# A change to a kernel

A Trainium2 kernel in Tile for eight cores. Each change is traced through the code before it is run; then its result is given, and at the end why.

## The inputs

From the reference program:

~~~python
kernel_name = 'mk_xattn_seq_d2_seqx_r8_f164f6'
~~~

The reference program's inputs, by name, type and shape, before any split over the cores:

~~~text
x: bfloat16 [8, 256, 160]
ctx_768: bfloat16 [8, 512, 96]
L0_xattn_n1_g: bfloat16 [160]
L0_xattn_n1_b: bfloat16 [160]
L0_xattn_q1: bfloat16 [160, 160]
L0_xattn_k1: bfloat16 [160, 160]
L0_xattn_v1: bfloat16 [160, 160]
L0_xattn_o1_w: bfloat16 [160, 160]
L0_xattn_o1_b: bfloat16 [160]
L0_xattn_n2_g: bfloat16 [160]
L0_xattn_n2_b: bfloat16 [160]
L0_xattn_q2: bfloat16 [160, 160]
L0_xattn_k2: bfloat16 [96, 160]
L0_xattn_v2: bfloat16 [96, 160]
L0_xattn_o2_w: bfloat16 [160, 160]
L0_xattn_o2_b: bfloat16 [160]
L0_xattn_n3_g: bfloat16 [160]
L0_xattn_n3_b: bfloat16 [160]
L0_xattn_ff_w1: bfloat16 [160, 1280]
L0_xattn_ff_b1: bfloat16 [1280]
L0_xattn_ff_w2: bfloat16 [640, 160]
L0_xattn_ff_b2: bfloat16 [160]
L1_xattn_Wq: bfloat16 [160, 160]
L1_xattn_Wk: bfloat16 [96, 160]
L1_xattn_Wv: bfloat16 [96, 160]
L1_xattn_Wq_ca: bfloat16 [4, 160]
L1_xattn_Wk_ca: bfloat16 [96, 160]
L1_xattn_Wv_ca: bfloat16 [96, 160]
L1_xattn_Wout: bfloat16 [160, 160]
L1_xattn_b_out: bfloat16 [160]
~~~

## The kernel

This version passes the check below.

~~~python
from concourse import mybir
import concourse.bass as bass
BF = mybir.dt.bfloat16
F32 = mybir.dt.float32
I32 = mybir.dt.int32
ACTF = mybir.ActivationFunctionType
ALU = mybir.AluOpType
AX = mybir.AxisListType
ET = mybir.EngineType
def input_shard_spec():
    b = ("core_a", "core_b", "hbm")
    return {"x": (b, None, None), "ctx_768": (b, None, None)}
def kernel(tc, ins, outs):
    nc = tc.nc
    out = outs[0]
    L0 = lambda n: ins["L0_xattn_" + n]
    L1 = lambda n: ins["L1_xattn_" + n]
    S8 = 8.0 ** -0.5
    S20 = 20.0 ** -0.5
    G = nc.gpsimd
    V = nc.vector
    A = nc.scalar
    with (
        tc.tile_pool(name="sb", bufs=1) as sb,
        tc.tile_pool(name="pp", bufs=4) as pp,
        tc.psum_pool(name="ps", bufs=1) as psp,
    ):
        def T(name, shape, dt=BF):
            return sb.tile(shape, dt, name=name)
        cnt = [0, 0]
        def PB(bank, shape, dt=F32):
            cnt[0] += 1
            return psp.tile(shape, dt, name="b%d_%d" % (bank, cnt[0]), offset=2048 * bank)
        def MS(shape, dt=F32):
            return PB(7, shape, dt)
        def AV(shape=(128, 512), dt=F32):
            return PB(6, list(shape), dt)
        def SC():
            cnt[1] ^= 1
            return PB(3 - 3 * cnt[1], [128, 3, 512])
        def mm(o, l, r, start=True, stop=True, **kw):
            nc.tensor.matmul(o, l, r, start=start, stop=stop, **kw)
        with tc.manual_schedule(engines={ET.PE, ET.DVE, ET.Activation, ET.Pool}):
            def wload(name, src, bias=None):
                t = T(name, [81 if bias is not None else 80, 2, src.shape[1]])
                SP.dma_start(out=t[0:80], in_=src.rearrange("(k p) n -> p k n", p=80))
                if bias is not None:
                    SP.dma_start(out=t[80:81, 1, :], in_=bias.rearrange("(o n) -> o n", o=1))
                return t
            def gbload(n):
                t = T(n + "gb_b", [80, 2, 2])
                with nc.allow_non_contiguous_dma(reason="tiny"):
                    SP.dma_start(out=t[:, 0, :], in_=L0(n + "_g").rearrange("(k p) -> p k", p=80))
                    SP.dma_start(out=t[:, 1, :], in_=L0(n + "_b").rearrange("(k p) -> p k", p=80))
                return t, T(n + "gb", [80, 2, 2], F32)
            def load(name, src):
                t = T(name, list(src.shape))
                SP.dma_start(out=t[:], in_=src[:, :])
                return t
            SP = nc.sync
            x = T("x", [128, 2, 160])
            SP.dma_start(out=x[:], in_=ins["x"][0].rearrange("(p h) d -> p h d", h=2))
            ctx = T("ctx", [128, 4, 96])
            A.dma_start(out=ctx[:], in_=ins["ctx_768"][0].rearrange("(p t) d -> p t d", t=4))
            k2 = T("k2", [96, 160])
            A.dma_start(out=k2[:], in_=L0("k2")[:, :])
            q1 = wload("q1", L0("q1"))
            gb1b, gb1 = gbload("n1")
            k1 = wload("k1", L0("k1"))
            v1 = wload("v1", L0("v1"))
            v2 = load("v2", L0("v2"))
            o1 = wload("o1", L0("o1_w"), L0("o1_b"))
            gb2b, gb2 = gbload("n2")
            q2 = wload("q2", L0("q2"))
            wk = load("wk", L1("Wk"))
            wv = load("wv", L1("Wv"))
            wq = wload("wq", L1("Wq"))
            ca = T("ca", [4, 96])
            SP.dma_start(out=ca[:], in_=ins["ctx_768"][0, 508:512, :])
            wqca = load("wqca", L1("Wq_ca"))
            wkca = load("wkca", L1("Wk_ca"))
            wvca = load("wvca", L1("Wv_ca"))
            wo = wload("wo", L1("Wout"), L1("b_out"))
            o2 = wload("o2", L0("o2_w"), L0("o2_b"))
            gb3b, gb3 = gbload("n3")
            w1 = wload("w1", L0("ff_w1"), L0("ff_b1"))
            w2 = T("w2", [128, 5, 160])
            SP.dma_start(out=w2[:], in_=L0("ff_w2").rearrange("(k p) n -> p k n", p=128))
            b2z = T("b2z", [81, 160])
            nhalf = T("nhalf", [128, 1], F32)
            V.memset(nhalf[:], -0.5)
            warm = T("warm", [128, 1], F32)
            A.activation(warm[:], nhalf[:], ACTF.Exp)
            pid = T("pidx", [128, 1], I32)
            G.iota(pid[:], pattern=[[0, 1]], base=0, channel_multiplier=1)
            lid = T("lidx", [128, 4], I32)
            G.iota(lid[:], pattern=[[1, 4]], base=0, channel_multiplier=0)
            ident = T("ident", [128, 128])
            G.memset(ident[:], 0.0)
            G.affine_select(out=ident[:], in_=ident[:], compare_op=ALU.not_equal, fill=1.0, base=0,
                            pattern=[[-1, 128]], channel_multiplier=1)
            pl = T("plh", [128, 1], I32)
            V.tensor_scalar(pl[:], pid[:], 31, 3, ALU.bitwise_and, ALU.logical_shift_right)
            plf = T("plf", [128, 1], F32)
            V.tensor_copy(plf[:], pl[:])
            mask = T("mask", [128, 4], F32)
            V.tensor_scalar(mask[:], lid[:], plf[:, 0:1], None, ALU.is_equal)
            def ln_stats(xin, n):
                st = T("st" + n, [128, 6], F32)
                mv = T("mv" + n, [128, 2], F32)
                rs = T("rs" + n, [128, 1], F32)
                V.bn_stats(st[:], xin)
                V.bn_aggr(mv[:], st[:])
                V.tensor_scalar(rs[:], mv[:, 1:2], 1e-5, None, ALU.add)
                G.tensor_tensor(rs[:], rs[:], nhalf[:], ALU.pow)
                return mv, rs
            def ln_norm(xin, n, mv, rs):
                xn = T("xn" + n, [128, 160])
                V.tensor_scalar(xn[:], xin, mv[:, 0:1], rs[:, 0:1], ALU.subtract, ALU.mult)
                return xn
            def transp80(src, pt, ident_n=128):
                for k in range(2):
                    nc.tensor.transpose(pt[:, k, :], src[:, 80 * k:80 * k + 80], ident[:ident_n, :ident_n])
            def ln_hT(xn, gb, hT, cols, banks):
                if len(banks) == 1:
                    pt = PB(banks[0], [80, 2, 128], BF)
                    ps = [pt[:, 0, :], pt[:, 1, :]]
                else:
                    ps = [PB(bk, [80, 128], BF)[:] for bk in banks]
                for k in range(2):
                    nc.tensor.transpose(ps[k], xn[:, 80 * k:80 * k + 80], ident[:])
                for k in range(2):
                    if k < len(banks) - 1:
                        A.activation(hT[0:80, k, cols], ps[k], ACTF.Identity, bias=gb[:, 1, k:k + 1], scale=gb[:, 0, k:k + 1])
                    else:
                        V.tensor_scalar(hT[0:80, k, cols], ps[k], gb[:, 0, k:k + 1], gb[:, 1, k:k + 1], ALU.mult, ALU.add)
            reps = {}
            def rep(w, name):
                r = T(name, [80, 2, 4, 32])
                G.tensor_copy(r[:], w[0:80, :, None, 128:160].to_broadcast([80, 2, 4, 32]))
                reps[id(w)] = r
            def wblk(w, k, blk):
                if blk == 0:
                    return w[0:80, k, 0:128]
                return reps[id(w)][:, k].rearrange("p a b -> p (a b)")
            def projT(ps, w, blk, hT, cols):
                for k in range(2):
                    mm(ps, wblk(w, k, blk), hT[0:80, k, cols], start=(k == 0), stop=(k == 1))
            def qmask(ps, dst):
                V.tensor_tensor(dst, ps[:, None, :].to_broadcast([128, 4, 128]),
                                mask[:, :, None].to_broadcast([128, 4, 128]), ALU.mult)
            ctxT = T("ctxT", [96, 512])
            kT2 = T("kT2", [128, 2, 512])
            va2 = T("va2", [128, 4, 20, 9])
            V.memset(va2[:, :, :, 8:9], 1.0)
            va1 = T("va1", [128, 2, 20, 9])
            V.memset(va1[:, :, :, 8:9], 1.0)
            va3 = T("va3", [128, 4, 8, 21])
            V.memset(va3[:, :, :, 20:21], 1.0)
            h1T = T("h1T", [80, 2, 256])
            kT1 = T("kT1", [128, 2, 256])
            qm1 = [T("qm1%d" % hf, [128, 2, 4, 128]) for hf in range(2)]
            h0, h1 = slice(0, 128), slice(128, 256)
            pt = PB(0, [96, 512], BF)
            for t in range(4):
                nc.tensor.transpose(pt[:, 128 * t:128 * t + 128], ctx[:, t, :], ident[:])
            A.copy(ctxT[:], pt[:])
            stats = [ln_stats(x[:, hf, :], "1%d" % hf) for hf in range(2)]
            k2r = T("k2r", [96, 4, 32])
            G.tensor_copy(k2r[:], k2[:, None, 128:160].to_broadcast([96, 4, 32]))
            rep(q1, "q1r")
            rep(k1, "k1r")
            xns = [ln_norm(x[:, hf, :], "1%d" % hf, *stats[hf]) for hf in range(2)]
            V.tensor_copy(gb1[:], gb1b[:])
            ln_hT(xns[0], gb1, h1T, h0, (1, 2))
            pk2 = PB(3, [128, 512])
            mm(pk2[:], k2[:, 0:128], ctxT[:])
            ln_hT(xns[1], gb1, h1T, h1, (4, 5))
            pq0, pk0, pq1 = PB(6, [128, 128]), PB(7, [128, 256]), PB(0, [128, 128])
            projT(pq0[:], q1, 0, h1T, h0)
            projT(pk0[:], k1, 0, h1T, slice(0, 256))
            projT(pq1[:], q1, 1, h1T, h0)
            A.copy(kT2[:, 0, :], pk2[:])
            qmask(pq0[:], qm1[0][:, 0])
            A.copy(kT1[:, 0, :], pk0[:])
            qmask(pq1[:], qm1[0][:, 1])
            cnt[1] = 1
            def front():
                ps = MS([128, 256])
                projT(ps[:], k1, 1, h1T, slice(0, 256))
                V.tensor_copy(kT1[:, 1, :], ps[:])
                ps = AV([128, 320])
                for jt in range(2):
                    for k in range(2):
                        mm(ps[:, 160 * jt:160 * jt + 160], h1T[:, k, 128 * jt:128 * jt + 128], v1[0:80, k, :], start=(k == 0), stop=(k == 1))
                V.tensor_copy(va1[:, :, :, 0:8], ps[:].rearrange("p (t h d) -> p t h d", t=2, d=8))
            def rest1():
                for blk in range(2):
                    ps = MS([128, 128])
                    projT(ps[:], q1, blk, h1T, h1)
                    qmask(ps[:], qm1[1][:, blk])
                    yield 1
                ps = MS([128, 512])
                mm(ps[:], k2r[:].rearrange("p a b -> p (a b)"), ctxT[:])
                V.tensor_copy(kT2[:, 1, :], ps[:])
            def values(bank, w, va, d):
                ps = PB(bank, [128, 2, 512])
                for t in range(4):
                    mm(ps[:, t // 2, 160 * (t % 2):160 * (t % 2) + 160], ctxT[:, 128 * t:128 * t + 128], w[:])
                A.copy(va[:, :, :, 0:d].rearrange("p (c t) h d -> p c (t h) d", c=2), ps[:, :, 0:320].rearrange("p c (u d) -> p c u d", d=d))
            class Att:
                def __init__(self, units, smat, avmat, scale, fin, excl=True):
                    self.units, self.smat, self.avmat, self.scale, self.fin = units, smat, avmat, scale, fin
                    self.av, self.first, self.excl = None, True, excl
            tasks = []
            def spawn(gen, at=None, excl=True):
                try:
                    t = [gen, next(gen), at is not None, excl]
                    tasks.insert(len(tasks) if at is None else at, t)
                    return t
                except StopIteration:
                    pass
            def step(t):
                try:
                    t[1] = next(t[0])
                except StopIteration:
                    tasks.remove(t)
            def pull():
                free, ran = True, False
                for i, t in enumerate(list(tasks)):
                    if t[1] > 0:
                        t[1] -= 1
                        if i == 0 and t[1] < 2:
                            free = not t[3]
                    elif free and not ran:
                        step(t)
                        ran = t[3] or not t[2]
            def lazy(gen):
                yield 0
                yield from gen
            def finish(t):
                while t in tasks:
                    step(t)
            def finish_all():
                while tasks:
                    step(tasks[0])
            def groups_of(a):
                gs = [a.units[i:i + 3] for i in range(0, len(a.units), 3)]
                return [Group(a, us, i == len(gs) - 1) for i, us in enumerate(gs)]
            class Group:
                def __init__(self, a, us, last):
                    self.a, self.us, self.last = a, us, last
                def scores(self):
                    self.sc = SC()
                    for s, u in enumerate(self.us):
                        self.a.smat(u, self.sc[:, s, :])
                def consume(self):
                    self.p = pp.tile([128, 3, 512], BF, name="p")
                    m = len(self.us)
                    A.activation(self.p[:, 0:m, :], self.sc[:, 0:m, :], ACTF.Exp, scale=self.a.scale)
                def post(self):
                    a = self.a
                    if a.av is None:
                        a.av = AV([128, 512], F32)
                    for s, u in enumerate(self.us):
                        a.avmat(u, self.p[:, s, :], a)
                    if self.last:
                        spawn(a.fin(a.av), sum(t[2] for t in tasks), a.excl)
            def stream(items, pre=None, hooks={}):
                n = len(items)
                for it in items[0:2]:
                    it.scores()
                if pre:
                    pre()
                for g, it in enumerate(items):
                    it.consume()
                    last = getattr(it, "last", False)
                    if last:
                        it.post()
                    if g + 2 < n:
                        items[g + 2].scores()
                    if not last and not (g + 1 < n and getattr(items[g + 1], "last", False)):
                        pull()
                    if not last:
                        it.post()
                    if g < n - 1 and not (getattr(items[g + 1], "last", False)):
                        pull()
                    if g in hooks:
                        hooks[g]()
            def attn8(qm, kT, va, njt, fin, excl=True):
                units = []
                for kk in range(njt):
                    units += [(rg, kk, rg, 0) for rg in range(4)]
                units += [(4, jt, jt % 4, 1) for jt in range(njt)]
                def smat(u, o):
                    g, jt, rg, blk = u
                    r = slice(32 * rg, 32 * rg + 32)
                    mm(o, kT[r, blk, 128 * jt:128 * jt + 128], qm[r, blk, :, :].rearrange("p a b -> p (a b)"))
                def avmat(u, p, a):
                    g, jt, rg, blk = u
                    for lh in range(4):
                        h = 4 * g + lh
                        mm(a.av[:, 9 * h:9 * h + 9], p[:, 128 * lh:128 * lh + 128], va[:, jt, h, :],
                           start=a.first, stop=True, skip_group_check=True)
                        a.first = False
                return Att(units, smat, avmat, S8, fin, excl)
            RL = T("RL", [128, 104], F32)
            G.memset(RL[:], 1.0)
            rcol = {"10": 0, "11": 20, "20": 40, "21": 60, "30": 80, "ca": 88, "31": 96}
            def norm(av, H, d, n, P=128):
                a3 = av[:P, 0:H * (d + 1)].rearrange("p (h e) -> p h e", e=d + 1)
                rl = RL[:P, rcol[n]:rcol[n] + H]
                V.reciprocal(rl, a3[:, :, d])
                o = T("on" + n, [P, H, d])
                V.tensor_tensor(o[:], a3[:, :, 0:d], rl[:, :, None].to_broadcast([P, H, d]), ALU.mult)
                return o[:].rearrange("p h e -> p (h e)")
            rep(q2, "q2r")
            G.memset(b2z[:], 0.0)
            SP.dma_start(out=b2z[80:81, :], in_=L0("ff_b2").rearrange("(o n) -> o n", o=1))
            def gap20(w, name, rows):
                g = T(name, [rows, 8, 32])
                G.memset(g[:], 0.0)
                G.tensor_copy(g[:, :, 0:20], w[:].rearrange("p (h d) -> p h d", d=20))
                return g[:].rearrange("p h e -> p (h e)")
            kT3 = T("kT3", [128, 2, 512])
            wkg = gap20(wk, "wkg", 96)
            sel = T("sel", [80, 4, 32])
            G.memset(sel[:], 0.0)
            G.affine_select(out=sel[:], in_=sel[:], compare_op=ALU.not_equal, fill=1.0, base=0,
                            pattern=[[-20, 4], [-1, 32]], channel_multiplier=1)
            G.memset(sel[:, :, 20:32], 0.0)
            E = T("E", [96, 2, 128])
            G.memset(E[:], 1.0)
            G.affine_select(out=E[:], in_=E[:], compare_op=ALU.is_ge, fill=0.0, base=0,
                            pattern=[[95, 2], [190, 128]], channel_multiplier=-255)
            G.affine_select(out=E[:], in_=E[:], compare_op=ALU.is_ge, fill=0.0, base=254,
                            pattern=[[-95, 2], [-190, 128]], channel_multiplier=255)
            hmask = T("hmask", [80, 2, 8])
            G.memset(hmask[:], 1.0)
            G.affine_select(out=hmask[:], in_=hmask[:], compare_op=ALU.is_ge, fill=0.0, base=0,
                            pattern=[[80, 2], [-20, 8]], channel_multiplier=1)
            G.affine_select(out=hmask[:], in_=hmask[:], compare_op=ALU.is_ge, fill=0.0, base=19,
                            pattern=[[-80, 2], [20, 8]], channel_multiplier=-1)
            wqg = T("wqg", [128, 2, 8, 32])
            G.memset(wqg[:], 0.0)
            xg = T("xg", [128, 2, 8, 32])
            G.memset(xg[:], 0.0)
            G.memset(xg[:, :, :, 20:21], 1.0)
            qcn = T("qcn", [96, 8, 32])
            qcT = T("qcT", [128, 2, 96])
            wqT = T("wqT", [80, 2, 160])
            kb = T("kb", [80, 2, 8, 4])
            vb = T("vb", [80, 2, 8, 4])
            Mt = T("Mt", [80, 2, 32])
            Nt = T("Nt", [32, 160])
            wqcag = gap20(wqca, "wqcag", 4)
            caT = ctxT[:].rearrange("p (t j) -> p t j", j=128)[:, :, 127]
            oTs = {}
            for n in ("10", "11", "20", "21", "30", "31"):
                oTs[n] = T("oT" + n, [81, 2, 128])
                G.memset(oTs[n][64:81, 1, :], 1.0)
            def otrans(o, n):
                pt = MS([80, 2, 128], BF)
                transp80(o, pt)
                V.tensor_copy(oTs[n][0:80], pt[:])
                return oTs[n]
            def oproj(oT, w, res, xo, bank=7):
                ps = PB(bank, [128, 160])
                mm(ps[:], oT[0:80, 0, :], w[0:80, 0, :], True, False)
                mm(ps[:], oT[0:81, 1, :], w[0:81, 1, :], False, True)
                V.tensor_tensor(xo, ps[:], res, ALU.add)
            def chain(av, n, w, res, xo, gb, gbb, hT, banks, lazily=False):
                if lazily:
                    yield 0
                o = norm(av, 20, 8, n)
                yield 0
                oT = otrans(o, n)
                yield 0
                oproj(oT, w, res, xo)
                mv, rs = ln_stats(xo, n + "n")
                if gbb is not None:
                    V.tensor_copy(gb[:], gbb[:])
                yield 3
                xn = ln_norm(xo, n + "n", mv, rs)
                ln_hT(xn, gb, hT, slice(0, 128), banks)
                yield 0
            x1 = [T("x1%d" % h, [128, 160], F32) for h in range(2)]
            x2 = [T("x2%d" % h, [128, 160], F32) for h in range(2)]
            x3 = [T("x3%d" % h, [128, 160], F32) for h in range(2)]
            h2T = [T("h2T%d" % h, [80, 2, 128]) for h in range(2)]
            qm2 = [T("qm2%d" % h, [128, 2, 4, 128]) for h in range(2)]
            h3T = [T("h3T%d" % h, [81, 2, 128]) for h in range(2)]
            for h in range(2):
                G.memset(h3T[h][64:81, 1, :], 1.0)
            chain1_ready = []
            def chain1(hf):
                def f(av):
                    yield from chain(av, "1%d" % hf, o1, x[:, hf, :], x1[hf][:], gb2, gb2b if hf == 0 else None, h2T[hf], ((7, 2), (7,))[hf], hf == 1)
                    for blk in range(2):
                        ps = MS([128, 128])
                        projT(ps[:], q2, blk, h2T[hf], slice(0, 128))
                        qmask(ps[:], qm2[hf][:, blk])
                        if blk == 0:
                            chain1_ready.append(hf)
                            yield 1
                return f
            def chain2(hf):
                def f(av):
                    yield from chain(av, "2%d" % hf, o2, x1[hf][:], x2[hf][:], gb3, gb3b if hf == 0 else None, h3T[hf], ((7,), (7, 5))[hf])
                return f
            spawn_rest = lambda: (front(), spawn(lazy(rest1())))
            stream([g for hf in range(2) for g in groups_of(attn8(qm1[hf], kT1, va1, 2, chain1(hf)))], pre=spawn_rest)
            cA, cB = [t for t in tasks if t[2]]
            for t in [t for t in tasks if not t[2]]:
                finish(t)
            lo = 3 * cnt[1]
            pks = [PB(lo + 2 * b, [128, 512]) for b in range(2)]
            mm(pks[0][:], wkg[:, 0:128], ctxT[:])
            step(cA)
            A.copy(kT3[:, 0, :], pks[0][:])
            values(3 - lo, wv, va3, 20)
            step(cA)
            mm(pks[1][:], wkg[:, 128:256], ctxT[:])
            A.copy(kT3[:, 1, :], pks[1][:])
            values(lo, v2, va2, 8)
            step(cB)
            cnt[1] ^= 1
            def prepare():
                ps = MS([128, 320])
                for blk in range(2):
                    mm(ps[:, 160 * blk:160 * blk + 160], sel[:].rearrange("p a b -> p (a b)"), wq[:, blk, :])
                V.tensor_copy(wqg[:, :, :, 0:20], ps[:].rearrange("p (b h d) -> p b h d", b=2, d=20))
                yield 0
                ps = MS([96, 256])
                mm(ps[:], ca[:], wqcag)
                V.tensor_scalar(qcn[:].rearrange("p h e -> p (h e)"), ps[:], S20, None, ALU.mult)
                yield 0
                both = MS([80, 512])
                pt = both[:, 0:160].bitcast(BF).rearrange("p (a n) -> p a n", a=2)
                ps = both[:, 160:176].rearrange("p (i k t) -> p i k t", i=2, k=2)
                for a in range(2):
                    for b in range(2):
                        nc.tensor.transpose(pt[:, a, 80 * b:80 * b + 80], wq[:, b, 80 * a:80 * a + 80], ident[:80, :80])
                for i, w in enumerate((wkca, wvca)):
                    for k in range(2):
                        mm(ps[:, i, k, :], w[:, 80 * k:80 * k + 80], caT)
                V.tensor_copy(wqT[:], pt)
                for i, dst in enumerate((kb, vb)):
                    V.tensor_tensor(dst[:], ps[:, i, :, None, :].to_broadcast([80, 2, 8, 4]),
                                    hmask[:, :, :, None].to_broadcast([80, 2, 8, 4]), ALU.mult)
            def token_weights(bank):
                pt, pm, pn = PB(bank, [128, 2, 96], BF), PB(bank + 1, [80, 2, 32]), PB(bank + 2, [32, 160])
                for blk in range(2):
                    nc.tensor.transpose(pt[:, blk, :], qcn[:, 4 * blk:4 * blk + 4, :].rearrange("p h e -> p (h e)"), ident[:96, :96])
                for b in range(2):
                    for a in range(2):
                        mm(pm[:, b, :], wqT[:, a, 80 * b:80 * b + 80], kb[:, a, :, :].rearrange("p h t -> p (h t)"), start=(a == 0), stop=(a == 1))
                for a in range(2):
                    mm(pn[:], vb[:, a, :, :].rearrange("p h t -> p (h t)"), wo[0:80, a, :], start=(a == 0), stop=(a == 1))
                def leave():
                    A.copy(Nt[:], pn[:])
                    A.copy(qcT[:], pt[:])
                    A.activation(Mt[:], pm[:], ACTF.Copy, scale=S20)
                return leave
            class FF1:
                def __init__(self, hf, bank):
                    self.hf, self.g, self.a = hf, PB(bank, [128, 2, 512]), PB(bank + 2, [128, 512])
                    self.ge, self.ff, self.f4 = T("ge%d" % hf, [128, 640]), T("ff%d" % hf, [128, 512]), T("f4%d" % hf, [128, 128])
                def mms(self, lo, hi):
                    gf = self.g[:].rearrange("p a b -> p (a b)")
                    for i in range(lo, hi):
                        f = (5, 6, 7, 8, 9, 4, 0, 1, 2, 3)[i]
                        d = gf[:, 128 * i:128 * i + 128] if i < 6 else self.a[:, 128 * (i - 6):128 * (i - 6) + 128]
                        h = h3T[self.hf]
                        mm(d, w1[0:80, 0, 128 * f:128 * f + 128], h[0:80, 0, :], True, False)
                        mm(d, w1[0:81, 1, 128 * f:128 * f + 128], h[0:81, 1, :], False, True)
                def gelu(self):
                    A.activation(self.ge[:], self.g[:].rearrange("p a b -> p (a b)")[:, 0:640], ACTF.Gelu)
                def mult(self):
                    V.tensor_tensor(self.ff[:], self.a[:], self.ge[:, 0:512], ALU.mult)
                def mult_pool(self):
                    av = T("av%d" % self.hf, [128, 512])
                    A.copy(av[:], self.a[:])
                    G.tensor_tensor(self.ff[:], av[:], self.ge[:, 0:512], ALU.mult)
                def mult2(self):
                    V.tensor_tensor(self.f4[:], self.g[:, 1, 128:256], self.ge[:, 512:640], ALU.mult)
            xgT = T("xgT", [128, 2, 256])
            qT3 = T("qT3", [128, 2, 256])
            mnx = [T("mnx%d" % h, [96, 2, 4], F32) for h in range(2)]
            def ff2(fm):
                hf = fm.hf
                ps = AV([128, 160], F32)
                mm(ps[:], h3T[hf][0:81, 1, :], b2z[:], True, False)
                for f in range(4):
                    mm(ps[:], fm.ff[:, 128 * f:128 * f + 128], w2[:, f, :], start=False, stop=False)
                yield
                mm(ps[:], fm.f4[:], w2[:, 4, :], start=False, stop=True)
                V.tensor_tensor(xg[:, hf, :, 0:20], ps[:].rearrange("p (h d) -> p h d", d=20),
                                x2[hf][:].rearrange("p (h d) -> p h d", d=20), ALU.add)
                yield
                V.tensor_tensor(x3[hf][:], ps[:], x2[hf][:], ALU.add)
                yield
            def xtrans(hf, bank=7):
                cols = slice(128 * hf, 128 * hf + 128)
                pt = PB(bank, [128, 2, 128], BF)
                for blk in range(2):
                    nc.tensor.transpose(pt[:, blk, :], xg[:, hf, 4 * blk:4 * blk + 4, :].rearrange("p h e -> p (h e)"), ident[:])
                (A.copy if hf == 0 else V.tensor_copy)(xgT[:, :, cols], pt[:])
            def qproj3(hf, copy):
                cols = slice(128 * hf, 128 * hf + 128)
                ps = MS([128, 2, 128])
                for cb in range(2):
                    for rb in range(2):
                        mm(ps[:, cb, :], wqg[:, rb, 4 * cb:4 * cb + 4, :].rearrange("p h e -> p (h e)"), xgT[:, rb, cols],
                           start=(rb == 0), stop=(rb == 1))
                copy(qT3[:, :, cols], ps[:])
            def ca_scores(hf, banks):
                cols = slice(128 * hf, 128 * hf + 128)
                ps = [PB(b, [96, 2, 128]) for b in banks]
                for blk in range(2):
                    for lh in range(4):
                        r = slice(32 * lh, 32 * lh + 32)
                        mm(ps[lh][:, blk, :], qcT[r, blk, :], xgT[r, blk, cols])
                return [lambda lh=lh: V.tensor_reduce(mnx[hf][:, :, lh], ps[lh][:], AX.X, ALU.max, negate=True) for lh in range(4)]
            fA = []
            def early_ff():
                fA.append(FF1(0, 3 - 3 * (1 - cnt[1])))
                fA[0].mms(0, 2)
            spawn(lazy(prepare()))
            stream([g for hf in range(2) for g in groups_of(attn8(qm2[hf], kT2, va2, 4, chain2(hf)))], hooks={12: early_ff})
            for t in [t for t in tasks if not t[2]]:
                finish(t)
            cB = tasks[0]
            fA = fA[0]
            lo = 3 - 3 * (1 - cnt[1])
            hi = 3 - lo
            fA.mms(2, 5)
            step(cB)
            fA.mms(5, 6)
            fA.gelu()
            fA.mms(6, 8)
            step(cB)
            fA.mms(8, 10)
            fA.mult_pool()
            token_weights(hi)()
            fA2 = ff2(fA)
            next(fA2)
            finish(cB)
            fA.mult2()
            next(fA2)
            fB = FF1(1, hi)
            fB.mms(0, 4)
            xtrans(0, lo)
            fB.mms(4, 6)
            fB.gelu()
            A.activation(warm[:], nhalf[:], ACTF.Exp)
            m0 = ca_scores(0, (lo, lo + 1, lo + 2, 7))
            fB.mms(6, 10)
            next(fA2)
            for f in m0[:2]:
                f()
            fB.mult()
            fB.mult2()
            for f in m0[2:]:
                f()
            qproj3(0, V.tensor_copy)
            p2T = T("p2T", [32, 256])
            mine = [T("mine%d" % h, [128, 160]) for h in range(2)]
            qcm = T("qcm", [128, 2, 96])
            class G3:
                def __init__(self, hf, heads, bank):
                    self.hf, self.heads = hf, heads
                    cols = slice(128 * hf, 128 * hf + 128)
                    self.sc = PB(bank, [128, 3, 512])
                    for s, h in enumerate(heads):
                        r = slice(32 * (h % 4), 32 * (h % 4) + 32)
                        for jt in range(4):
                            mm(self.sc[:, s, 128 * jt:128 * jt + 128], kT3[r, h // 4, 128 * jt:128 * jt + 128], qT3[r, h // 4, cols])
                def exp(self):
                    m = len(self.heads)
                    self.p = pp.tile([128, 3, 512], BF, name="p")
                    A.activation(self.p[:, 0:m, :], self.sc[:, 0:m, :], ACTF.Exp, scale=S20)
                def av(self, av):
                    for s, h in enumerate(self.heads):
                        for jt in range(4):
                            mm(av[:, 21 * h:21 * h + 21], self.p[0:127, s, 128 * jt:128 * jt + 128], va3[0:127, jt, h, :],
                               start=(h == 0 and jt == 0), stop=True, skip_group_check=True)
            def ca_query():
                V.tensor_copy(qcn[:, :, 20:21], mnx[0][:].rearrange("p b l -> p (b l)")[:, :, None])
                pt = MS([128, 2, 96], BF)
                for blk in range(2):
                    nc.tensor.transpose(pt[:, blk, :], qcn[:, 4 * blk:4 * blk + 4, :].rearrange("p h e -> p (h e)"), ident[:96, :96])
                V.tensor_copy(qcm[:], pt[:])
            class CA:
                def __init__(self, jt, bank):
                    self.jt = jt
                    self.s3, self.sm = PB(7, [128, 192]), PB(bank, [128, 3, 512])
                    for blk in range(2):
                        for lh in (3, 0, 1, 2):
                            r = slice(32 * lh, 32 * lh + 32)
                            d = self.s3[:, 96 * blk:96 * blk + 96] if lh == 3 else self.sm[:, lh, 96 * blk:96 * blk + 96]
                            mm(d, xgT[r, blk, 128 * jt:128 * jt + 128], qcm[r, blk, :])
                def exp(self):
                    self.p = T("p3%d" % self.jt, [128, 4, 192])
                    A.activation(self.p[:, 3, :], self.s3[:], ACTF.Exp)
                    A.activation(self.p[:, 0:3, :], self.sm[:, :, 0:192], ACTF.Exp)
                def av(self, av):
                    for h in range(8):
                        c = 96 * (h // 4)
                        mm(av[0:96, 21 * h:21 * h + 21], self.p[:, h % 4, c:c + 96], xg[:, self.jt, h, 0:21],
                           start=(self.jt == 0 and h == 0), stop=True, skip_group_check=True)
            fB2 = ff2(fB)
            next(fB2)
            next(fB2)
            a0 = G3(0, (0, 1, 2), lo)
            a0.exp()
            xtrans(1)
            a1 = G3(0, (3, 4, 5), hi)
            a1.exp()
            qproj3(1, V.tensor_copy)
            ca_query()
            next(fB2)
            s0 = CA(0, lo)
            s0.exp()
            avA = AV()
            a0.av(avA)
            s1 = CA(1, hi)
            s1.exp()
            a1.av(avA)
            a2 = G3(0, (6, 7), lo)
            a2.exp()
            cav = MS([96, 512])
            s0.av(cav)
            s1.av(cav)
            c1 = norm(cav, 8, 20, "ca", 96)
            b0 = G3(1, (0, 1, 2), hi)
            b0.exp()
            pt = MS([80, 2, 96], BF)
            transp80(c1, pt, 96)
            c1T = T("c1T", [80, 2, 96])
            V.tensor_copy(c1T[:], pt[:])
            a2.av(avA)
            p2s = MS([96, 8, 4])
            for k in range(2):
                mm(p2s[:].rearrange("p h t -> p (h t)"), c1T[:, k, :], Mt[:, k, :], start=(k == 0), stop=(k == 1))
            mx = T("mx", [96, 8], F32)
            V.tensor_reduce(mx[:], p2s[:], AX.X, ALU.max)
            sd = T("sd", [96, 8, 4], F32)
            V.tensor_tensor(sd[:], p2s[:], mx[:, :, None].to_broadcast([96, 8, 4]), ALU.subtract)
            o = norm(avA, 8, 20, "30")
            pe = T("pe", [96, 8, 4], F32)
            A.activation(pe[:], sd[:], ACTF.Exp)
            b1 = G3(1, (3, 4, 5), lo)
            b1.exp()
            pt = MS([80, 2, 128], BF)
            transp80(o, pt)
            avB = AV()
            b0.av(avB)
            sme = T("sme", [96, 8], F32)
            V.tensor_reduce(sme[:], pe[:], AX.X, ALU.add)
            rsm = T("rsm", [96, 8], F32)
            V.reciprocal(rsm[:], sme[:])
            p2 = T("p2", [96, 8, 4])
            V.tensor_tensor(p2[:], pe[:], rsm[:, :, None].to_broadcast([96, 8, 4]), ALU.mult)
            oT = oTs["30"]
            V.tensor_copy(oT[0:80], pt[:])
            b2 = G3(1, (6, 7), hi)
            b2.exp()
            pq = MS([32, 256])
            mm(pq[:], p2[:].rearrange("p h t -> p (h t)"), E[:].rearrange("p h j -> p (h j)"))
            V.tensor_copy(p2T[:], pq[:])
            b1.av(avB)
            pa, po = PB(lo, [128, 160]), PB(lo + 1, [128, 160])
            mm(pa[:], oT[0:80, 0, :], wo[0:80, 0, :], True, False)
            mm(pa[:], oT[0:81, 1, :], wo[0:81, 1, :], False, False)
            mm(pa[:], p2T[:, 0:128], Nt[:], False, True)
            V.tensor_tensor(mine[0][:], pa[:], x3[0][:], ALU.add)
            b2.av(avB)
            o = norm(avB, 8, 20, "31")
            pt = MS([80, 2, 128], BF)
            transp80(o, pt)
            oT = oTs["31"]
            V.tensor_copy(oT[0:80], pt[:])
            mm(po[:], p2T[:, 128:256], Nt[:], True, False)
            mm(po[:], oT[0:80, 0, :], wo[0:80, 0, :], False, False)
            mm(po[:], oT[0:81, 1, :], wo[0:81, 1, :], False, True)
            V.tensor_tensor(mine[1][:], po[:], x3[1][:], ALU.add)
        every = [T("every%d" % h, [128, 8, 160]) for h in range(2)]
        with tc.collective(replica_groups=[list(range(8))], shared_outs=[e[:] for e in every], sems=2) as cc:
            incs = [cc.remote_dma_broadcast_einops(every[h][:], mine[h][:], remote_sem=cc.sems[h],
                                                   repeat="R p f -> S p R f") for h in range(2)]
            for h in range(2):
                cc.wait_inc(cc.sems[h], incs[h], acquire=[every[h][:]])
                nc.sync.dma_start(out=out[:, :, :].rearrange("r (p h) d -> h p r d", h=2)[h], in_=every[h][:])
~~~

## The check

Each version is built for the chip and then run in the instruction-level simulator with its race detector on. The run must end, and the outputs must be finite and agree with the reference within bounds. A version can fail by a data race, a semaphore race, a deadlock, NaN or inf, wrong values, a read of memory that it has not written, or a refusal by the build. The simulator fills memory that was never written with NaN and refuses most reads of bytes that still belong to an earlier tile. Tile gives a tile its slot at its first write; tiles of one tag take their slots in the order in which the code first writes them, while other ready work may be reordered; a deadlock over slots is found when the kernel is built.

## Change 1, to the kernel above

~~~diff
--- before.py
+++ after.py
@@ -382,6 +382,8 @@
                     V.tensor_copy(gb[:], gbb[:])
                 yield 3
                 xn = ln_norm(xo, n + "n", mv, rs)
+                if n == "21":
+                    yield 0
                 ln_hT(xn, gb, hT, slice(0, 128), banks)
                 yield 0
             x1 = [T("x1%d" % h, [128, 160], F32) for h in range(2)]
@@ -478,15 +480,11 @@
                     A.activation(self.ge[:], self.g[:].rearrange("p a b -> p (a b)")[:, 0:640], ACTF.Gelu)
                 def mult(self):
                     V.tensor_tensor(self.ff[:], self.a[:], self.ge[:, 0:512], ALU.mult)
-                def mult_pool(self):
-                    av = T("av%d" % self.hf, [128, 512])
-                    A.copy(av[:], self.a[:])
-                    G.tensor_tensor(self.ff[:], av[:], self.ge[:, 0:512], ALU.mult)
                 def mult2(self):
                     V.tensor_tensor(self.f4[:], self.g[:, 1, 128:256], self.ge[:, 512:640], ALU.mult)
             xgT = T("xgT", [128, 2, 256])
             qT3 = T("qT3", [128, 2, 256])
-            mnx = [T("mnx%d" % h, [96, 2, 4], F32) for h in range(2)]
+            mnx = T("mnx", [96, 2, 4])
             def ff2(fm):
                 hf = fm.hf
                 ps = AV([128, 160], F32)
@@ -514,14 +512,14 @@
                         mm(ps[:, cb, :], wqg[:, rb, 4 * cb:4 * cb + 4, :].rearrange("p h e -> p (h e)"), xgT[:, rb, cols],
                            start=(rb == 0), stop=(rb == 1))
                 copy(qT3[:, :, cols], ps[:])
-            def ca_scores(hf, banks):
-                cols = slice(128 * hf, 128 * hf + 128)
-                ps = [PB(b, [96, 2, 128]) for b in banks]
+            def ca_scores(bank):
+                pm, p3 = PB(bank, [96, 3, 2, 256]), AV([96, 2, 128])
                 for blk in range(2):
                     for lh in range(4):
                         r = slice(32 * lh, 32 * lh + 32)
-                        mm(ps[lh][:, blk, :], qcT[r, blk, :], xgT[r, blk, cols])
-                return [lambda lh=lh: V.tensor_reduce(mnx[hf][:, :, lh], ps[lh][:], AX.X, ALU.max, negate=True) for lh in range(4)]
+                        mm(p3[:, blk, :] if lh == 3 else pm[:, lh, blk, 0:128], qcT[r, blk, :], xgT[r, blk, 0:128])
+                V.tensor_reduce(mnx[:, :, 3], p3[:], AX.X, ALU.max, negate=True)
+                V.tensor_reduce(mnx[:, :, 0:3].rearrange("p b l -> p l b"), pm[:, :, :, 0:128], AX.X, ALU.max, negate=True)
             fA = []
             def early_ff():
                 fA.append(FF1(0, 3 - 3 * (1 - cnt[1])))
@@ -541,12 +539,13 @@
             fA.mms(6, 8)
             step(cB)
             fA.mms(8, 10)
-            fA.mult_pool()
+            fA.mult()
             token_weights(hi)()
             fA2 = ff2(fA)
             next(fA2)
+            step(cB)
+            fA.mult2()
             finish(cB)
-            fA.mult2()
             next(fA2)
             fB = FF1(1, hi)
             fB.mms(0, 4)
@@ -554,16 +553,10 @@
             fB.mms(4, 6)
             fB.gelu()
             A.activation(warm[:], nhalf[:], ACTF.Exp)
-            m0 = ca_scores(0, (lo, lo + 1, lo + 2, 7))
+            next(fA2)
+            ca_scores(lo)
+            qproj3(0, V.tensor_copy)
             fB.mms(6, 10)
-            next(fA2)
-            for f in m0[:2]:
-                f()
-            fB.mult()
-            fB.mult2()
-            for f in m0[2:]:
-                f()
-            qproj3(0, V.tensor_copy)
             p2T = T("p2T", [32, 256])
             mine = [T("mine%d" % h, [128, 160]) for h in range(2)]
             qcm = T("qcm", [128, 2, 96])
@@ -586,7 +579,7 @@
                             mm(av[:, 21 * h:21 * h + 21], self.p[0:127, s, 128 * jt:128 * jt + 128], va3[0:127, jt, h, :],
                                start=(h == 0 and jt == 0), stop=True, skip_group_check=True)
             def ca_query():
-                V.tensor_copy(qcn[:, :, 20:21], mnx[0][:].rearrange("p b l -> p (b l)")[:, :, None])
+                V.tensor_copy(qcn[:, :, 20:21], mnx[:].rearrange("p b l -> p (b l)")[:, :, None])
                 pt = MS([128, 2, 96], BF)
                 for blk in range(2):
                     nc.tensor.transpose(pt[:, blk, :], qcn[:, 4 * blk:4 * blk + 4, :].rearrange("p h e -> p (h e)"), ident[:96, :96])
@@ -609,19 +602,21 @@
                         c = 96 * (h // 4)
                         mm(av[0:96, 21 * h:21 * h + 21], self.p[:, h % 4, c:c + 96], xg[:, self.jt, h, 0:21],
                            start=(self.jt == 0 and h == 0), stop=True, skip_group_check=True)
+            a0 = G3(0, (0, 1, 2), lo)
+            a0.exp()
+            fB.mult()
+            fB.mult2()
+            a1 = G3(0, (3, 4, 5), hi)
+            a1.exp()
+            ca_query()
             fB2 = ff2(fB)
             next(fB2)
             next(fB2)
-            a0 = G3(0, (0, 1, 2), lo)
-            a0.exp()
-            xtrans(1)
-            a1 = G3(0, (3, 4, 5), hi)
-            a1.exp()
-            qproj3(1, V.tensor_copy)
-            ca_query()
-            next(fB2)
             s0 = CA(0, lo)
             s0.exp()
+            xtrans(1, 7)
+            qproj3(1, V.tensor_copy)
+            next(fB2)
             avA = AV()
             a0.av(avA)
             s1 = CA(1, hi)
~~~

### Trace

1. The hunks, in the diff's order.
 - `chain`: an extra `yield 0` after `ln_norm`, only for n "21".
 - `FF1`: `mult_pool` is removed, with its tile `av0`. `mnx` becomes one bf16 tile [96, 2, 4].
 - `ca_scores(bank)`: `pm` [96, 3, 2, 256] in three banks from `bank`, `p3` in bank 6, and two `tensor_reduce` into `mnx`.
 - Middle schedule: `fA.mult()` on Vector, and `step(cB)` and `fA.mult2()` ahead of `finish(cB)`.
 - Next: the third `next(fA2)` precedes `ca_scores(lo)`, then `qproj3(0)`, then `fB.mms(6, 10)`.
 - `ca_query` reads `mnx[:]`.
 - Tail: `a0` precedes `fB.mult`, then `a1`, `ca_query`, `fB2`, `s0`, `xtrans(1, 7)`, `qproj3(1, ...)`.

2. Bank numbers. `cnt[1] = 1` before the first stream. That stream has 10 units per half, so 4 groups per half and 8 toggles, which leaves 1. `cnt[1] ^= 1` then gives 0. The second stream has 20 units per half, 7 groups per half, 14 toggles, which leaves 0. So `lo = 3 - 3*(1-0) = 0` and `hi = 3`. At hook 12 all 14 score tiles are already written (the last at g = 11), so `early_ff` computes the same 0. `fA.g` holds banks 0-1 and `fA.a` bank 2. `fB.g` holds 3-4 and `fB.a` 5.

3. Where does `cB` stand at each step? `spawn` runs `norm` and stops. Step 1 does `otrans`, step 2 does `oproj` and the statistics (`yield 3`). The new third `step(cB)` runs `ln_norm` and stops at the new yield. `finish(cB)` then runs `ln_hT` and loops until the task is gone. The yield is reached for "21" alone, so `pull` counting for "10", "11" and "20" is unchanged. `cB = tasks[0]` still picks the same task.

4. `ln_hT` for hf 1 uses banks 7 and 5. Bank 5 was `pn` of `token_weights(3)`, read by `A.copy(Nt[:], pn[:])` in the immediately called `leave`. Bank 7 was `oproj`'s `ps`, read by the `V.tensor_tensor` add. Both readers are written before the new tiles' first writes, so the release order is plain.

5. `fA.mult()`: `V.tensor_tensor(self.ff[:], self.a[:], self.ge[:, 0:512], ALU.mult)`. One input is PSUM and one SBUF, which the Trainium skill's PSUM page allows (at most one tensor input from PSUM). `ge` was written by `fA.gelu()` and all of `a` by `mms(8, 10)`. `ff` is then written before `next(fA2)` uses it. Does anything still call `mult_pool`? Its only call was replaced.

6. `ff2(fA)`: the first `next` opens the group in bank 6, whose former tile (the attention `av`) was read by `norm` at spawn. Between it and the second `next`, PE writes only banks 7 and 5, so no start flag clears the open group. `fA.mult2()` writes `f4` before the second `next`. The third `next` reads `ps` into `x3[0]`, before `p3` claims bank 6. All three are still called.

7. `xtrans(0, 0)` takes bank 0: its last readers are `gelu` and `mult`, and bank 1's last reader is `mult2`, all earlier. `A.copy` then writes `xgT[:, :, 0:128]`.

8. `ca_scores(0)`. `pm` is 3 x 512 fp32 = 6144 bytes, banks 0, 1, 2; `pm[:, lh]` is exactly one bank. For lh 0, 1, 2 the row tile starts at 32*lh and writes bank lh; lh 3 writes bank 6. Could two row tiles share a bank? No, each has its own. Each output is 128 columns, inside one bank. The second blk's start flag clears bits of the first blk's bank, but nothing accumulates there, and the data stays.

9. The reduces. First: input [96, 2, 128], output `mnx[:, :, 3]`, [96, 2]. Second: input `pm[:, :, :, 0:128]`, dims lh, blk, 128; output [96, 3, 2] as "p l b", element step 1 for l and 4 for b. So (lh, blk) lands at `mnx[blk, lh]`, and `p (b l)` in `ca_query` gives head 4*blk+lh, which matches `qcn`. The two writes cover all 8 entries. The unwritten columns 128:256 of `pm` are not read.

10. Is bf16 output of a max reduce a refusal or an error in value? No sum is accumulated, so a low-precision accumulation rule has no sum to object to; the printed lines do not show the builder's test for max, which leaves some doubt. In value, the former fp32 result was rounded to bf16 on its copy into `qcn`, so the same number arrives. SBUF output in bf16 starts on 2-byte multiples, which is element alignment.

11. `qproj3(0)` takes bank 7, last held by `ln_hT`'s tile, read there. `fB.mms(6, 10)` writes i = 6..9 into `fB.a`, bank 5, after `ln_hT`'s bank 5 tile was read. Does PE stall in a cycle? PE waits for `x3[0]`, `xgT` and `ln_hT`, none of which needs a later PE instruction.

12. Tail. `a0` writes banks 0-2 after both reduces. `fB.mult` and `fB.mult2` read 3, 4 and 5 before `a1` writes them. `ca_query` takes bank 7 after the `qT3` copy; its write of `qcn[:, :, 20:21]` follows the transposes of `qcn` in `token_weights`. `fB2`'s first `next` takes bank 6 after `p3` was reduced; `ff` and `f4` of half 1 exist.

13. `s0 = CA(0, 0)` writes bank 7 after `qcm` was copied and banks 0-2 after `a0.exp`. It reads only `xgT` columns 0:128. `xtrans(1, 7)` follows `s0.exp`, and `xg[:, 1]` was written by the second `next(fB2)`. `qproj3(1)` fills `qT3` columns 128:256 before `b0`. The third `next(fB2)` reads bank 6 before `avA` starts. `s1` uses columns 128:256, now written, with banks 3-5 free after `a1.exp`.

14. The `p` tag: `a0` and `a1` are live together, then `a2`, with four slots; their `av` reads precede the third and fourth later allocations as written. No slot cycle appears.

15. Weighing: every bank handover has its last reader written ahead of the next first write, and every moved read has its writer earlier. The riskiest new access is the second reduce over three banks into the bf16 permuted `mnx`; its indices close in step 9 and its rounding in step 10. The residual risk is a builder check on that bf16 output. The forecast is that it passes.

Verdict before the run: it passes the check (chance of passing: 82 in 100).

### Result

The version passed the check.

## Why change 1 passed

A near version deadlocked:

~~~text
concourse.bass_interp.DeadlockException: Deadlock detected!
Tile b6_76_941 (needed by I-945, InstMatmult from kernel.py::42) is waiting for a slot of tag 'offset=12288 bytes=2048 bufs=1 align_bytes=32' of pool 'ps' (bufs=1); all of that tag's slots are held by b6_69_900.
If the tiles on a line above must be live at the same time, raise bufs= for their tag or give some of them another tag.
If tiles on the same bytes must be live at the same time, give one of them other bytes, for example with offset= or a larger ring window.
Core 0, ins I-946, InstMatmult from kernel.py::42 deadlocked waiting for instruction I-945, InstMatmult from kernel.py::42 to start in instruction I-946
[cut]
~~~

From that version to this one:

~~~diff
--- before.py
+++ after.py
@@ -554,5 +554,6 @@
             fB.gelu()
             A.activation(warm[:], nhalf[:], ACTF.Exp)
-            m0 = ca_scores(lo)
+            next(fA2)
+            ca_scores(lo)
             qproj3(0, V.tensor_copy)
             fB.mms(6, 10)
@@ -609,5 +610,4 @@
             a1.exp()
             ca_query()
-            next(fA2)
             fB2 = ff2(fB)
             next(fB2)
~~~

The place most likely to break is bank 6. Every bank 6 tile goes through `PB`, with `offset=2048 * bank` in a pool of `bufs=1`, so each has one slot, freed only after its last reader. `ff2(fA)` holds that slot with its `ps` until its third part, `V.tensor_tensor(x3[hf][:], ps[:], x2[hf][:], ALU.add)`. The new `ca_scores` asks for the same bank: `p3 = ... AV([96, 2, 128])`. Here `next(fA2)` stands directly before `ca_scores(lo)`, so the last read of `ps` is issued before the first matmul into `p3`.

In the near version that `next(fA2)` came only after `ca_query()`. The message fits: a matmul's tile `b6_76_941`, tag `offset=12288` (2048 x 6), waits for the slot held by `b6_69_900`. The number after `b6_` is `PB`'s count: the `ps` of `ff2(fA)` is call 69, and seven calls later (two in `ln_hT`, two in `FF1(1, hi)`, one in `xtrans`, then `pm` and `p3`) `p3` is call 76. The read that would free the slot came later in Vector's order, behind the `mnx` reduce of `p3`, which needs the waiting matmul. The rule, one slot held until its tile's last reader, comes from the message and the pool's `bufs=1`; a manual schedule keeps that order.

The passing kernel was protected because its `ca_scores` used banks `lo`, `lo + 1`, `lo + 2` and 7, with no bank 6 tile.

The trace in hindsight. The forecast was right. Step 6 decided it: the third `next` reads `ps` "before `p3` claims bank 6", which is exactly the edge the near version lacked; step 12 closes the next handover, from `p3` to the `ps` of `ff2(fB)`.

Recounted: `lo` 0 and `hi` 3, 14 toggles in the second stream, `pm` 6144 bytes in banks 0 to 2, and `mnx` index 4*blk+lh all hold. Two steps name a wrong reader, without effect on the verdict. Step 7 lists `mult` as a reader of bank 0, but `mult` reads `fA.a` in bank 2 and `ge` in SBUF; bank 0 was read by `gelu`. Step 12 has `fB.mult` and `fB.mult2` read bank 3, but they read banks 5 and 4; bank 3 was read by `fB.gelu()`, also ahead of `a1`. Step 5 is loose as well: the first two blocks of `a` come from `mms(6, 8)`, and `mms(8, 10)` only completes it.

Step 10 rested on a guess about the builder's check of a bf16 max reduce; the pass settles that the build accepts it. The pass settles nothing about the chip beyond the simulator.

To carry over. When a change under a manual schedule moves a result into a PSUM bank whose tag has one slot, find the tile that holds that bank and check that its last reader is issued before the new tile's first write, above all when that reader sits in a later part of a generator.
